# A change to a kernel

A Trainium2 kernel in Tile for eight cores. Each change is traced through the code before it is run; then its result is given, and at the end why.

## The inputs

From the reference program:

~~~python
kernel_name = 'mk_decoder_preln_d1_seqx_r4_d85932'
~~~

The reference program's inputs, by name, type and shape, before any split over the cores:

~~~text
x: bfloat16 [4, 512, 256]
ctx_1024: bfloat16 [4, 64, 256]
L0_attn_query_proj: bfloat16 [16, 16, 256]
L0_attn_key_proj: bfloat16 [16, 16, 256]
L0_attn_value_proj: bfloat16 [16, 64, 256]
L0_attn_output_proj: bfloat16 [256, 16, 64]
L0_xattn_fm_w: bfloat16 [16, 16]
L0_xattn_fm_b: bfloat16 [16]
L0_xattn_fc_w: bfloat16 [256, 512]
L0_xattn_fc_b: bfloat16 [256]
L0_ffn_W_r: bfloat16 [256, 256]
L0_ffn_W_k: bfloat16 [256, 256]
L0_ffn_W_v: bfloat16 [256, 256]
L0_ffn_mu_r: bfloat16 [256]
L0_ffn_mu_k: bfloat16 [256]
~~~

## The kernel

This version passes the check below.

~~~python
import ml_dtypes
import numpy as np
import concourse.bass as bass
from concourse import mybir
from concourse.libnrt import (
    PhysicalAddress,
    get_dma_mask_from_physical,
    logical_to_physical_core_id,
)
F = mybir.ActivationFunctionType
A = mybir.AluOpType
X = mybir.AxisListType.X
BF = mybir.dt.bfloat16
F32 = mybir.dt.float32
HF = mybir.dt.float16
POOL = mybir.EngineType.Pool
B_WO, B_FC, B_WV, B_RK, NB = 0, 8, 12, 14, 22
def input_shard_spec():
    ab = ("core_a", "core_b")
    every = ("core_a", "core_b", "hbm")
    return {
        "x": (ab, None, None),
        "ctx_1024": (ab, None, None),
        "L0_attn_query_proj": (None, "hbm", None),
        "L0_attn_key_proj": ("hbm", None, None),
        "L0_attn_value_proj": ("hbm", None, None),
        "L0_attn_output_proj": (every, None, None),
        "L0_xattn_fc_w": (every, None),
        "L0_ffn_W_r": (every, None),
        "L0_ffn_W_k": (every, None),
        "L0_ffn_W_v": (every, None),
    }
def _peer(arm, rank):
    lg = arm.logical - arm.logical % 8 + rank
    phys = logical_to_physical_core_id(lg % 128, arm.node_id_4, trn_type="TRN2")
    return PhysicalAddress.from_phys(phys), get_dma_mask_from_physical(arm.pa.phys, phys)
def _consts():
    c = np.zeros((128, 128 + 128 + 8 + 4 + 1), np.float32)
    i = np.arange(128)
    c[i, i] = 1.0
    c[:, 128:256] = i[:, None] // 16 == i[None, :] // 16
    c[:, 256:264] = i[:, None] // 16 == np.arange(8)[None, :]
    c[:, 264:268] = ((i[:, None] // 16) % 4 == np.arange(4)[None, :]) / 16.0
    c[:, 268] = np.where(i < 64, 1.0, -1.0)
    sel = np.zeros((16, 1024), np.float32)
    for h in range(16):
        sel[h, 64 * h : 64 * h + 64] = -1.0
    return c.astype(ml_dtypes.bfloat16), sel.astype(ml_dtypes.bfloat16), np.eye(128, dtype=np.float16)
def kernel(tc, ins, outs):
    nc = tc.nc
    out = outs[0]
    cst_np, sel_np, idh_np = _consts()
    cst_d = nc.inline_tensor(cst_np, name="cst_tab")
    sel_d = nc.inline_tensor(sel_np, name="sel_tab")
    idh_d = nc.inline_tensor(idh_np, name="idh_tab")
    ALL = [list(range(8))]
    with (
        tc.sbuf_pool(name="w", bufs=1) as wp,
        tc.sbuf_pool(name="wk", bufs=2) as kp,
        tc.psum_pool(name="px", bufs=1) as px,
        tc.manual_schedule(),
    ):
        def T(shape, dt, name):
            return wp.tile(shape, dt, name=name)
        xn = T([128, 4, 256], BF, "xn")
        cst = T([128, 269], BF, "cst")
        idh_t = T([128, 128], HF, "idh")
        sel = T([16, 1024], BF, "sel")
        wqk = T([128, 2, 256], BF, "wqk")
        wv = T([128, 4, 256], BF, "wv")
        wn = T([32, NB * 128], HF, "wn")
        wrk = T([32, 2, 256], HF, "wrk")
        mub = T([32, 2, 256], HF, "mub")
        fmw = T([16, 16], BF, "fmw")
        fmb_c = T([16, 1], BF, "fmb_c")
        fmb_r = T([1, 16], BF, "fmb_r")
        fcb = T([1, 256], BF, "fcb")
        ctx2 = T([128, 256], BF, "ctx2")
        xw = T([128, 2, 256], BF, "xw")
        g = T([128, 8, 2, 256], BF, "g")
        win = [T([128, 2, 256], HF, f"win{i}") for i in range(4)]
        all_w = T([128, 8, NB * 32], HF, "all_w")
        mine = T([128, NB * 32], HF, "mine")
        hrecv = T([128, 2], HF, "hrecv")
        hsend = T([128, 2], HF, "hsend")
        eps = T([128, 1], F32, "eps")
        ones = T([1, 128], BF, "ones")
        dum = T([128, 1], F32, "dum")
        zer = T([128, 512], BF, "zer")
        xr = ins["x"][0].rearrange("(t p) d -> p t d", p=128)
        nc.sync.dma_start(out=xn[:, 0:2, :], in_=xr[:, 0:2, :])
        nc.scalar.dma_start(out=xn[:, 2:4, :], in_=xr[:, 2:4, :])
        nc.sync.dma_start(out=cst[:], in_=cst_d[:, :])
        nc.scalar.dma_start(out=wqk[:, 1, :], in_=ins["L0_attn_key_proj"].rearrange("h k d -> (h k) d"))
        nc.sync.dma_start(out=wqk[:, 0, :], in_=ins["L0_attn_query_proj"].rearrange("k h d -> h k d"))
        nc.sync.dma_start(out=idh_t[:], in_=idh_d[:, :])
        nc.sync.dma_start(
            out=wv[:],
            in_=ins["L0_attn_value_proj"].rearrange("h v d -> (h v) d").rearrange("(t p) d -> p t d", p=128),
        )
        nc.gpsimd.dma_start(out=wn[:, 0:1024], in_=ins["L0_attn_output_proj"].rearrange("d h v -> d (h v)"))
        nc.gpsimd.dma_start(out=wn[:, 1024:1536], in_=ins["L0_xattn_fc_w"][:, :])
        nc.gpsimd.dma_start(out=wrk[:, 0, :], in_=ins["L0_ffn_W_r"][:, :])
        nc.gpsimd.dma_start(out=wrk[:, 1, :], in_=ins["L0_ffn_W_k"][:, :])
        nc.gpsimd.dma_start(
            out=mub[:, 0, :], in_=ins["L0_ffn_mu_r"].rearrange("(o p) -> o p", o=1).broadcast_to([32, 256])
        )
        nc.gpsimd.dma_start(
            out=mub[:, 1, :], in_=ins["L0_ffn_mu_k"].rearrange("(o p) -> o p", o=1).broadcast_to([32, 256])
        )
        nc.gpsimd.dma_start(out=wn[:, 1536:1792], in_=ins["L0_ffn_W_v"][:, :])
        nc.sync.dma_start(out=ctx2[0:64, :], in_=ins["ctx_1024"][0])
        nc.sync.dma_start(out=ctx2[64:128, :], in_=ins["ctx_1024"][0])
        nc.sync.dma_start(out=fmw[:], in_=ins["L0_xattn_fm_w"][:, :])
        nc.sync.dma_start(out=fmb_c[:], in_=ins["L0_xattn_fm_b"].rearrange("(p o) -> p o", o=1))
        nc.sync.dma_start(out=fmb_r[:], in_=ins["L0_xattn_fm_b"].rearrange("(o p) -> o p", o=1))
        nc.sync.dma_start(out=fcb[:], in_=ins["L0_xattn_fc_b"].rearrange("(o p) -> o p", o=1))
        nc.sync.dma_start(out=sel[:], in_=sel_d[:, :])
        pid = nc.sync.partition_id()
        half = pid & 1
        nc.sync.dma_start(out=xw[:], in_=ins["x"][0, bass.ds(half * 256, 256), :].rearrange("(t p) d -> p t d", p=128))
        ident = cst[:, 0:128]
        idh = idh_t[:]
        bmask = cst[:, 128:256]
        mk4 = cst[:, 264:268]
        nc.vector.memset(zer[:].bitcast(F32), 0.0)
        nc.vector.memset(eps[:], 1e-5)
        nc.scalar.activation(dum[:], eps[:], F.Abs_reciprocal_sqrt)
        nc.vector.memset(hrecv[:], 0.0)
        nc.vector.memset(ones[:], 1.0)
        vs = T([128, 8, 4, 2, 64], HF, "vs")
        for hi in range(2):
            nc.vector.memset(vs[:, hi::2, :, 1 - hi, :].bitcast(F32), 0.0)
        VB = T([128, 8, 2, 33], BF, "VB")
        cc_cm = tc.collective(
            replica_groups=ALL,
            shared_outs=[g[:], hrecv[:], all_w[:]] + [w_[:] for w_ in win],
            sems=8,
        )
        cc = cc_cm.__enter__()
        ps_cm = tc.psum_pool(name="ps", bufs=1)
        pp = ps_cm.__enter__()
        def S(shape=(128, 2, 512), dt=F32, name="s"):
            return pp.tile(list(shape), dt, name=name, tag="s", bufs=3)
        def O(shape=(128, 512), dt=F32, name="o"):
            return pp.tile(list(shape), dt, name=name, tag="o", bufs=1)
        def PX(shape=(128, 512), dt=F32, name="o"):
            return px.tile(list(shape), dt, name=name, tag="x", bufs=1)
        def warm(n, dst, cols=512):
            for _ in range(n):
                nc.tensor.matmul(dst, zer[:, 0:128], zer[:, 0:cols])
        wt = PX(name="wt")
        warm(8, wt[:])
        mv = T([128, 4, 2], F32, "mv")
        rs = T([128, 4], F32, "rs")
        xh = T([128, 4, 256], HF, "xh")
        bn = T([128, 4, 6], F32, "bn")
        wqkT = T([128, 2, 2, 128], HF, "wqkT")
        wvT = T([128, 2, 512], HF, "wvT")
        xT = T([128, 2, 512], HF, "xT")
        def stats(t):
            nc.vector.bn_stats(bn[:, t, :], xn[:, t, :])
        def aggr(t):
            nc.vector.bn_aggr(mv[:, t, :], bn[:, t, :])
            nc.scalar.activation(rs[:, t : t + 1], mv[:, t, 1:2], F.Abs_reciprocal_sqrt, bias=eps[:])
        tpx = [S((128, 512), HF, f"tpx{b}") for b in range(2)]
        def apply(t):
            nc.vector.tensor_scalar(
                xh[:, t, :], xn[:, t, :], mv[:, t, 0:1], rs[:, t : t + 1], op0=A.subtract, op1=A.mult
            )
            for b in range(2):
                nc.tensor.transpose(tpx[b][:, 128 * t : 128 * t + 128], xh[:, t, 128 * b : 128 * b + 128], idh)
        tpw = O((128, 2, 2, 128), BF, "tpw")
        for i in (1, 0):
            for b in range(2):
                nc.tensor.transpose(tpw[:, i, b, :], wqk[:, i, 128 * b : 128 * b + 128], ident)
        stats(0)
        stats(1)
        aggr(0)
        stats(2)
        aggr(1)
        stats(3)
        apply(0)
        aggr(2)
        warm(1, wt[:])
        apply(1)
        aggr(3)
        nc.scalar.copy(wqkT[:], tpw[:])
        nc.scalar.activation(dum[:], rs[:, 3:4], F.Exp, scale=-1.0)
        apply(2)
        apply(3)
        tpv = S((128, 2, 512), BF, "tpv")
        for b in range(2):
            for r in range(4):
                nc.tensor.transpose(tpv[:, b, 128 * r : 128 * r + 128], wv[:, r, 128 * b : 128 * b + 128], ident)
        nc.vector.tensor_copy(xT[:, 0, :], tpx[0][:])
        nc.vector.tensor_copy(xT[:, 1, :], tpx[1][:])
        warm(1, wt[:])
        def hmask(h):
            return cst[:, 256 + h : 257 + h].broadcast_to([128, 512])
        qT = T([128, 512], HF, "qT")
        kT = T([128, 512], HF, "kT")
        kM = [T([128, 512], HF, f"kM{i}") for i in range(8)]
        pk_, pq_ = O(name="pk_"), S((128, 512), F32, name="pq_")
        for i, dst in ((1, pk_), (0, pq_)):
            for b in range(2):
                nc.tensor.matmul(dst[:], wqkT[:, i, b, :], xT[:, b, :], start=b == 0, stop=b == 1)
        for b in range(2):
            nc.vector.tensor_copy(wvT[:, b, :], tpv[:, b, :])
        nc.vector.tensor_tensor(kM[0][:], pk_[:], hmask(0), op=A.mult)
        nc.scalar.mul(qT[:], pq_[:], 0.25)
        nc.scalar.copy(kT[:], pk_[:])
        def emit_kM(h):
            nc.gpsimd.tensor_tensor(kM[h][:], kT[:], hmask(h), op=A.mult)
        vN = T([128, 4, 8, 64], HF, "vN")
        def emit_v(t):
            vv = PX(name="vv") if t in (0, 3) else S((128, 512), F32, "vv") if t == 1 else O(name="vv")
            for b in range(2):
                nc.tensor.matmul(
                    vv[:], xT[:, b, 128 * t : 128 * t + 128], wvT[:, b, :], start=b == 0, stop=b == 1
                )
            dst = vN[:, t].rearrange("p h v -> p (h v)")
            nc.scalar.copy(dst, vv[:])
        def wsl(blk):
            return all_w[:, :, 32 * blk : 32 * blk + 32]
        WK = T([128, 2, 2, 256], HF, "WK")
        def emit_w_fold():
            wab = wn[:, B_RK * 128 :].rearrange("p (a i c) -> p a i c", a=2, i=2)
            nc.gpsimd.tensor_tensor(wab[:, 0], wrk[:], mub[:], op=A.mult)
            nc.gpsimd.tensor_tensor(wab[:, 1], wrk[:], wab[:, 0], op=A.subtract)
        def emit_w_pack():
            tw = PX((128, NB, 32), HF, "tw")
            for j in range(NB):
                nc.tensor.transpose(tw[:, j, :], wn[:, 128 * j : 128 * j + 128], idh[0:32, 0:32])
            nc.scalar.copy(mine[:], tw[:].rearrange("p a b -> p (a b)"))
            cc.remote_dma_broadcast_einops(all_w[:], mine[:], remote_sem=cc.sems[7], repeat="R p f -> S p R f")
        def emit_w_land():
            cc.wait_inc(cc.sems[7], 16, acquire=[all_w[:]])
            for ab in range(2):
                for c in range(2):
                    nc.gpsimd.tensor_copy(
                        WK[:, ab, c, :].rearrange("p (r j) -> p r j", r=8), wsl(B_RK + 4 * ab + 2 + c)
                    )
        B2 = T([128, 2, 2, 64], HF, "B2")
        bcol = T([128, 1], F32, "bcol")
        sgn = T([128, 1], F32, "sgn")
        KB = T([128, 4, 4, 64], BF, "KB")
        ctxT = T([128, 2, 128], HF, "ctxT")
        KT = T([128, 4, 64], BF, "KT")
        R16 = T([16, 8, 16], BF, "R16")
        FM = T([16, 8, 16], BF, "FM")
        br = T([1, 16, 16], BF, "br")
        def emit_ctx0():
            nc.gpsimd.tensor_copy(sgn[:], cst[:, 268:269])
            nc.gpsimd.memset(VB[:], 0.0)
            nc.gpsimd.memset(VB[0:64, :, 0, 32:33], 1.0)
            nc.gpsimd.memset(VB[64:128, :, 1, 32:33], 1.0)
            nc.gpsimd.tensor_copy(R16[:], ident[0:16, 0:16].unsqueeze(1).broadcast_to([16, 8, 16]))
            nc.gpsimd.tensor_copy(FM[:], fmw[:].unsqueeze(1).broadcast_to([16, 8, 16]))
            nc.gpsimd.tensor_copy(br[:], fmb_r[:].unsqueeze(1).broadcast_to([1, 16, 16]))
        def emit_ctx1():
            pc = PX((128, 256), F32, "pc")
            r16 = R16[:].rearrange("p a b -> p (a b)")
            nc.tensor.matmul(pc[:, 0:128], FM[:].rearrange("p a b -> p (a b)"), r16)
            nc.tensor.matmul(pc[:, 128:129], r16, fmb_c[:])
            for s in range(2):
                nc.vector.scalar_tensor_tensor(
                    B2[:, :, s, :], pc[:, 0:128].rearrange("p (g e) -> p g e", g=2), 1.0 - 2 * s,
                    bmask.rearrange("p (g e) -> p g e", g=2), op0=A.mult, op1=A.mult,
                )
            nc.vector.tensor_tensor(bcol[:], pc[:, 128:129], sgn[:], op=A.mult)
            tw = PX((128, 2, 128), BF, "tw")
            for b in range(2):
                nc.tensor.transpose(tw[:, b, :], ctx2[:, 128 * b : 128 * b + 128], ident)
            nc.vector.tensor_copy(ctxT[:], tw[:])
        def emit_ctx2():
            zc = PX((128, 512), F32, "zc")
            for gq in range(4):
                nc.tensor.matmul(
                    zc[:, 256 + 64 * gq : 320 + 64 * gq], B2[:, gq % 2].rearrange("p s e -> p (s e)"),
                    ctxT[:, gq // 2, 0:64],
                )
            for b in range(2):
                zb = zc[:, 128 * b : 128 * b + 128]
                nc.tensor.matmul(zb, ones[:], br[:].rearrange("p a b -> p (a b)")[:, 0:128], start=True, stop=False)
                nc.tensor.matmul(
                    zb.rearrange("p (g e) -> p g e", g=2), ctxT[:, b, :], B2[:, :, 0, :], start=False, stop=True
                )
            nc.scalar.activation(KT[:].rearrange("p g k -> p (g k)"), zc[:, 256:512], F.Exp, bias=bcol[:])
            zv = zc[:, 0:256].rearrange("p (i h e) -> p i h e", i=8, h=2)
            for h in range(2):
                rows = slice(64 * h, 64 * h + 64)
                nc.scalar.activation(VB[rows, :, h, 0:16], zv[rows, :, h, :], F.Exp)
                nc.scalar.activation(VB[rows, :, h, 16:32], zv[rows, :, h, :], F.Exp, scale=-1.0)
        def emit_kb(gq):
            nc.gpsimd.tensor_tensor(
                KB[:, gq],
                KT[:, gq, :].unsqueeze(1).broadcast_to([128, 4, 64]),
                mk4.unsqueeze(2).broadcast_to([128, 4, 64]),
                op=A.mult,
            )
        sums = T([128, 8, 4], F32, "sums")
        rec = T([128, 8, 4], F32, "rec")
        nmx = T([128, 8, 4], F32, "nmx")
        E = [kp.tile([128, 4, 512], HF, name=f"E{i}", tag=f"E{i}", bufs=1) for i in range(3)]
        sc = {}
        def emit_S(gi):
            h, m2 = gi // 2, gi % 2
            sc[gi] = S(name="sc")
            for j in range(2):
                m = 2 * m2 + j
                nc.tensor.matmul(sc[gi][:, j, :], kM[h][:, 128 * m : 128 * m + 128], qT[:])
        def emit_max(gi):
            h, m2 = gi // 2, gi % 2
            nc.vector.tensor_reduce(nmx[:, h, 2 * m2 : 2 * m2 + 2], sc[gi][:], op=A.max, axis=X, negate=True)
        def emit_exp(gi):
            h, m2 = gi // 2, gi % 2
            for j in range(2):
                m = 2 * m2 + j
                nc.scalar.activation(
                    E[h % 3][:, m, :], sc[gi][:, j, :], F.Exp, bias=nmx[:, h, m : m + 1],
                    accum_out=sums[:, h, m : m + 1],
                )
        def emit_vs(h, eng, ms=slice(0, 4)):
            n = ms.stop - ms.start
            nc.vector.reciprocal(rec[:, h, ms], sums[:, h, ms])
            eng.tensor_tensor(
                vs[:, h, ms, h % 2, :], vN[:, ms, h, :], rec[:, h, ms].unsqueeze(2).broadcast_to([128, n, 64]),
                op=A.mult,
            )
        po = [None]
        def emit_AV(h, ms=(0, 1, 2, 3)):
            hi = h % 2
            if hi == 0 and ms[0] == 0:
                po[0] = O(name="po")
            for m in ms:
                nc.tensor.matmul(
                    po[0][:], vs[:, h, m].rearrange("p a v -> p (a v)"), E[h % 3][:, m, :],
                    start=hi == 0 and m == 0, stop=hi == 1 and m == 3,
                )
        def emit_send(i):
            oT = kp.tile([128, 512], HF, name="oT")
            if i < 3:
                nc.vector.tensor_copy(oT[:], po[0][:])
            else:
                nc.vector.tensor_copy(oT[:, 0:256], po[0][:, 0:256])
                nc.scalar.copy(oT[:, 256:512], po[0][:, 256:512])
            for arm in tc.SwitchCoreId([POOL]):
                me = arm.logical % 8
                q = me % 2
                pa, mask = _peer(arm, me ^ 1)
                assert mask == 0xFFFF
                cc.remote_dma_fused(
                    [
                        bass.RemoteDMATransfer(
                            dma_engine_mask=mk,
                            src=oT[:, 256 * hf : 256 * hf + 256],
                            dst=bass.Dst(win[i][:, q, :], rid=to.rid, pnc=to.pnc, write_sem=cc.sems[i].sem),
                        )
                        for mk, hf, to in ((0x00FF, 1 - q, pa), (0xFF00, q, arm.pa))
                    ]
                )
        def emit_recv(i):
            cc.wait_inc(cc.sems[i], 16, acquire=[win[i][:]])
        emit_kM(1)
        emit_kM(2)
        emit_kM(3)
        emit_w_fold()
        emit_v(0)
        emit_v(1)
        emit_S(0)
        emit_max(0)
        emit_S(1)
        emit_max(1)
        emit_v(2)
        emit_v(3)
        for gi in range(16):
            h = gi // 2
            if gi + 2 < 16:
                emit_S(gi + 2)
            if gi == 15:
                emit_vs(7, nc.vector, slice(0, 2))
            if gi % 2 == 0 and h > 0:
                emit_vs(h - 1, nc.gpsimd if h != 7 else nc.vector)
                if 4 <= h + 3 < 8:
                    emit_kM(h + 3)
            if gi % 4 == 2 and gi > 2:
                emit_send((gi - 6) // 4)
            emit_exp(gi)
            if gi + 2 < 16:
                emit_max(gi + 2)
            if gi % 2 == 1 and h > 0:
                emit_AV(h - 1)
            if gi == 15:
                emit_AV(7, (0, 1))
            if gi == 0:
                wt_ = PX(name="wt")
                warm(4, wt_[:])
            elif gi == 3:
                emit_ctx0()
            elif gi == 5:
                emit_w_pack()
            elif gi == 7:
                emit_ctx1()
            elif gi == 9:
                emit_ctx2()
                emit_kb(0)
                emit_kb(1)
            elif gi == 11:
                emit_kb(2)
                emit_kb(3)
            elif gi == 12:
                emit_w_land()
            elif gi == 15:
                emit_recv(0)
                emit_recv(1)
        emit_vs(7, nc.vector, slice(2, 4))
        nc.scalar.activation(dum[:], sums[:, 7, 3:4], F.Abs_reciprocal_sqrt)
        emit_AV(7, (2, 3))
        emit_send(3)
        emit_recv(2)
        emit_recv(3)
        ps_cm.__exit__(None, None, None)
        pq_cm = tc.psum_pool(name="pq", bufs=1)
        pq = pq_cm.__enter__()
        x1 = {
            1: px.tile([128, 256], F32, name="x1b", tag="x", bufs=1),
            0: pq.tile([128, 256], F32, name="x1a", tag="xa", bufs=1),
        }
        for t in (1, 0):
            nc.tensor.matmul(x1[t][:], ident, xw[:, t, :], start=True, stop=False, skip_group_check=True)
        for i in range(4):
            for t in (1, 0):
                for q in range(2):
                    nc.tensor.matmul(
                        x1[t][:].rearrange("p (r j) -> p r j", r=8),
                        win[i][:, q, 128 * t : 128 * t + 128], wsl(B_WO + 4 * q + i),
                        start=False, stop=(i == 3 and q == 1), skip_group_check=True,
                    )
        def S2(shape, dt, name):
            return pq.tile(list(shape), dt, name=name, tag="s2", bufs=2)
        def O2(shape, dt, name):
            return pq.tile(list(shape), dt, name=name, tag="o2", bufs=2)
        TT = (1, 0)
        def layernorm(dst):
            mv_ = kp.tile([128, 2, 2], F32, name="mvp")
            rs_ = kp.tile([128, 2], F32, name="rsp")
            bn_ = kp.tile([128, 2, 6], F32, name="bnp")
            for t in TT:
                nc.vector.bn_stats(bn_[:, t, :], x1[t][:])
                nc.vector.bn_aggr(mv_[:, t, :], bn_[:, t, :])
                nc.scalar.activation(rs_[:, t : t + 1], mv_[:, t, 1:2], F.Abs_reciprocal_sqrt, bias=eps[:])
            for t in TT:
                nc.vector.tensor_scalar(
                    dst[t][:], x1[t][:], mv_[:, t, 0:1], rs_[:, t : t + 1], op0=A.subtract, op1=A.mult
                )
            return rs_
        xq = [T([128, 256], HF, f"xq{t}") for t in range(2)]
        rs2 = layernorm(xq)
        nc.scalar.activation(dum[:], rs2[:, 0:1], F.Exp, scale=-1.0)
        Q, sn, st, mxT, ET, mx, qTt = {}, {}, {}, {}, {}, {}, {}
        sn[1] = S2((128, 4, 256), F32, "sn")
        warm(6, sn[1][:, 0:2, :].rearrange("p a b -> p (a b)"))
        for t in TT:
            tq = O2((128, 2, 128), HF, "tq")
            for b in range(2):
                nc.tensor.transpose(tq[:, b, :], xq[t][:, 128 * b : 128 * b + 128], idh)
            qTt[t] = kp.tile([128, 2, 128], HF, name="qTt")
            nc.vector.tensor_copy(qTt[t][:], tq[:])
        for t in TT:
            zq = O2((128, 4, 128), F32, "zq")
            for gq in range(4):
                nc.tensor.matmul(zq[:, gq, :], B2[:, gq % 2].rearrange("p s e -> p (s e)"), qTt[t][:, gq // 2, :])
            Q[t] = kp.tile([128, 4, 128], BF, name="Q")
            nc.scalar.activation(Q[t][:], zq[:], F.Exp, bias=bcol[:])
        sn[0] = S2((128, 4, 256), F32, "sn")
        for t in TT:
            for gq in range(4):
                nc.tensor.matmul(sn[t][:, gq, :], Q[t][:, gq, :], KB[:, gq].rearrange("p h k -> p (h k)"))
            nc.tensor.matmul(x1[t][:], ones[:], fcb[:], start=False, stop=False, skip_group_check=True)
            mx[t] = kp.tile([128, 16], BF, name="mx")
            nc.vector.tensor_reduce(mx[t][:], sn[t][:].rearrange("p g (h k) -> p (g h) k", k=64), op=A.max, axis=X)
        wt = O2((128, 512), F32, "wt2")
        warm(3, wt[:])
        for t in TT:
            tm = O2((16, 128), BF, "tm")
            nc.tensor.transpose(tm[:], mx[t][:], ident)
            mxT[t] = kp.tile([16, 128], BF, name="mxT")
            nc.scalar.copy(mxT[t][:], tm[:])
            st[t] = S2((128, 8, 128), F32, "st")
            for i in range(8):
                c = 128 * (i % 2)
                nc.tensor.matmul(
                    st[t][:, i, :], KB[:, i // 2].rearrange("p h k -> p (h k)")[:, c : c + 128], Q[t][:, i // 2, :],
                    start=i % 4 == 0, stop=False, skip_group_check=True,
                )
            for i in range(8):
                nc.tensor.matmul(
                    st[t][:, i, :], sel[:, 128 * i : 128 * i + 128], mxT[t][:], start=False, stop=True,
                    skip_group_check=True,
                )
            ET[t] = kp.tile([128, 8, 128], BF, name="ET")
            nc.scalar.activation(ET[t][:], st[t][:], F.Exp)
        for t in TT:
            u = S2((128, 2, 512), F32, "u")
            for i in range(8):
                c = 66 * (i % 4)
                nc.tensor.matmul(
                    u[:, i // 4, c : c + 66], ET[t][:, i, :], VB[:, i].rearrange("p h f -> p (h f)"),
                    start=True, stop=True, skip_group_check=True,
                )
            ru = kp.tile([128, 2, 8], F32, name="ru")
            ob = kp.tile([128, 2, 8, 32], BF, name="ob")
            uv = u[:, :, 0:264].rearrange("p b (h f) -> p b h f", f=33)
            nc.vector.reciprocal(ru[:], uv[:, :, :, 32])
            obf = ob[:].rearrange("p b h f -> p (b h f)")
            oTt = kp.tile([128, 4, 128], BF, name="oTt")
            for b in range(2):
                nc.vector.tensor_tensor(
                    ob[:, b], uv[:, b, :, 0:32], ru[:, b].unsqueeze(2).broadcast_to([128, 8, 32]), op=A.mult
                )
                to = O2((128, 2, 128), BF, "to")
                for c in range(2):
                    nc.tensor.transpose(to[:, c, :], obf[:, 256 * b + 128 * c : 256 * b + 128 * c + 128], ident)
                nc.scalar.copy(oTt[:, 2 * b : 2 * b + 2, :], to[:])
            for c in range(4):
                nc.tensor.matmul(
                    x1[t][:].rearrange("p (r j) -> p r j", r=8), oTt[:, c, :], wsl(B_FC + c),
                    start=False, stop=c == 3, skip_group_check=True,
                )
        nc.scalar.activation(dum[:], ET[0][:, 0, 0:1], F.Abs_reciprocal_sqrt, bias=eps[:])
        rs3 = layernorm(xq)
        nc.scalar.activation(dum[:], rs3[:, 0:1], F.Tanh)
        xp = T([128, 2, 257], HF, "xp")
        kt = S2((128, 2, 2, 128), F32, "kt")
        rn = S2((128, 2, 256), F32, "rn")
        for t in TT:
            tq = O2((128, 2, 128), HF, "tq")
            for b in range(2):
                nc.tensor.transpose(tq[:, b, :], xq[t][:, 128 * b : 128 * b + 128], idh)
            nc.vector.tensor_copy(xp[:, :, 1 + 128 * t : 129 + 128 * t], tq[:])
            if t == 1:
                nc.vector.tensor_copy(hsend[:], tq[:, :, 127])
                for arm in tc.SwitchCoreId([POOL]):
                    me = arm.logical % 8
                    if me % 2 == 0:
                        pa, mask = _peer(arm, me ^ 1)
                        cc.remote_dma(
                            hrecv[:], hsend[:], remote_sem=cc.sems[4], pid=pa.pnc, routing_id=pa.rid,
                            dma_engine_mask=mask,
                        )
                    else:
                        cc.wait_inc(cc.sems[4], 16, acquire=[hrecv[:]])
        nc.vector.tensor_copy(xp[:, :, 0], hrecv[:])
        y = T([128, 2, 256], BF, "y")
        for t in TT:
            cur = slice(1 + 128 * t, 129 + 128 * t)
            prv = slice(128 * t, 128 + 128 * t)
            for d in range(2):
                n = 0
                for ab, sl in ((0, cur), (1, prv)):
                    for c in range(2):
                        nc.tensor.matmul(
                            kt[:, t, d, :], WK[:, ab, c, 128 * d : 128 * d + 128], xp[:, c, sl],
                            start=n == 0, stop=n == 3,
                        )
                        n += 1
            n = 0
            for ab, sl in ((0, cur), (1, prv)):
                for c in range(2):
                    nc.tensor.matmul(
                        rn[:, t, :].rearrange("p (r j) -> p r j", r=8), xp[:, c, sl], wsl(B_RK + 4 * ab + c),
                        start=n == 0, stop=n == 3,
                    )
                    n += 1
            kr = kp.tile([128, 2, 128], F32, name="kr")
            nc.scalar.activation(kr[:], kt[:, t], F.Relu, scale=0.5**0.5)
            ka = kp.tile([128, 2, 128], BF, name="ka")
            nc.scalar.activation(ka[:], kr[:], F.Square)
            th = kp.tile([128, 256], F32, name="th")
            nc.scalar.activation(th[:], rn[:, t, :], F.Tanh, scale=0.5)
            kv = O2((128, 256), F32, "kv")
            for d in range(2):
                nc.tensor.matmul(
                    kv[:].rearrange("p (r j) -> p r j", r=8), ka[:, d, :], wsl(B_WV + d), start=d == 0, stop=d == 1
                )
            tmp = kp.tile([128, 256], F32, name="tmp")
            nc.vector.scalar_tensor_tensor(tmp[:], th[:], 1.0, kv[:], op0=A.add, op1=A.mult)
            nc.vector.tensor_tensor(y[:, t, :], tmp[:], x1[t][:], op=A.add)
            for arm in tc.SwitchCoreId([POOL]):
                me = arm.logical % 8
                pa, mask = _peer(arm, 0)
                cc.remote_dma(
                    g[:, me, t, :], y[:, t, :], remote_sem=cc.sems[5 + t], pid=pa.pnc, routing_id=pa.rid,
                    dma_engine_mask=mask,
                )
        for t in TT:
            for arm in tc.SwitchCoreId([POOL, mybir.EngineType.SP]):
                me = arm.logical % 8
                if me == 0:
                    tot = 0
                    for r in range(8):
                        src, _ = _peer(arm, r)
                        tot += bin(get_dma_mask_from_physical(src.phys, arm.pa.phys)).count("1")
                    cc.wait_inc(cc.sems[5 + t], tot, acquire=[g[:, :, t, :]])
                    nc.sync.dma_start(
                        out=out.rearrange("b (h t p) d -> p (b h) t d", h=2, p=128)[:, :, t, :], in_=g[:, :, t, :]
                    )
        pq_cm.__exit__(None, None, None)
        cc_cm.__exit__(None, None, None)
~~~

## The check

Each version is built for the chip and then run in the instruction-level simulator with its race detector on. The run must end, and the outputs must be finite and agree with the reference within bounds. A version can fail by a data race, a semaphore race, a deadlock, NaN or inf, wrong values, a read of memory that it has not written, or a refusal by the build. The simulator fills memory that was never written with NaN and refuses most reads of bytes that still belong to an earlier tile. Tile gives a tile its slot at its first write; tiles of one tag take their slots in the order in which the code first writes them, while other ready work may be reordered; a deadlock over slots is found when the kernel is built. The race detector takes semaphore waits and drains, with what follows from them, as order. Queue order serves between TensorE's matmuls and transposes, except in the row-tile case below; on another engine it does not order a compute instruction's write after an earlier compute instruction's read, whatever the distance. It also counts as data races, when nothing orders them, two engines on one PSUM bank and 32-partition quadrant, reads included; two matmuls from different row tiles of one tiling mode into one bank and quadrant; and two Pool instructions in which different Q7 cores both read or both write the same 16 partitions, the cores being counted from each operand's start partition. A wait on an engine's compute instruction covers its earlier compute instructions. Most reads of SBUF or PSUM bytes last written under another tensor's name are refused, padding included.

## Change 1, to the kernel above

~~~diff
--- before.py
+++ after.py
@@ -228,11 +228,13 @@
             wab = wn[:, B_RK * 128 :].rearrange("p (a i c) -> p a i c", a=2, i=2)
             nc.gpsimd.tensor_tensor(wab[:, 0], wrk[:], mub[:], op=A.mult)
             nc.gpsimd.tensor_tensor(wab[:, 1], wrk[:], wab[:, 0], op=A.subtract)
-        def emit_w_pack():
-            tw = PX((128, NB, 32), HF, "tw")
+        tws = {}
+        def emit_w_pack0():
+            tws["w"] = PX((128, NB, 32), HF, "tw")
             for j in range(NB):
-                nc.tensor.transpose(tw[:, j, :], wn[:, 128 * j : 128 * j + 128], idh[0:32, 0:32])
-            nc.scalar.copy(mine[:], tw[:].rearrange("p a b -> p (a b)"))
+                nc.tensor.transpose(tws["w"][:, j, :], wn[:, 128 * j : 128 * j + 128], idh[0:32, 0:32])
+        def emit_w_pack1():
+            nc.scalar.copy(mine[:], tws["w"][:].rearrange("p a b -> p (a b)"))
             cc.remote_dma_broadcast_einops(all_w[:], mine[:], remote_sem=cc.sems[7], repeat="R p f -> S p R f")
         def emit_w_land():
             cc.wait_inc(cc.sems[7], 16, acquire=[all_w[:]])
@@ -258,23 +260,27 @@
             nc.gpsimd.tensor_copy(R16[:], ident[0:16, 0:16].unsqueeze(1).broadcast_to([16, 8, 16]))
             nc.gpsimd.tensor_copy(FM[:], fmw[:].unsqueeze(1).broadcast_to([16, 8, 16]))
             nc.gpsimd.tensor_copy(br[:], fmb_r[:].unsqueeze(1).broadcast_to([1, 16, 16]))
-        def emit_ctx1():
-            pc = PX((128, 256), F32, "pc")
+        def emit_ctx_t0():
+            tws["c"] = PX((128, 2, 128), BF, "tw")
+            for b in range(2):
+                nc.tensor.transpose(tws["c"][:, b, :], ctx2[:, 128 * b : 128 * b + 128], ident)
+        def emit_ctx_t1():
+            nc.vector.tensor_copy(ctxT[:], tws["c"][:])
+        def emit_ctx_b0():
+            pc = tws["b"] = PX((128, 256), F32, "pc")
             r16 = R16[:].rearrange("p a b -> p (a b)")
             nc.tensor.matmul(pc[:, 0:128], FM[:].rearrange("p a b -> p (a b)"), r16)
             nc.tensor.matmul(pc[:, 128:129], r16, fmb_c[:])
+        def emit_ctx_b1():
+            pc = tws["b"]
             for s in range(2):
                 nc.vector.scalar_tensor_tensor(
                     B2[:, :, s, :], pc[:, 0:128].rearrange("p (g e) -> p g e", g=2), 1.0 - 2 * s,
                     bmask.rearrange("p (g e) -> p g e", g=2), op0=A.mult, op1=A.mult,
                 )
             nc.vector.tensor_tensor(bcol[:], pc[:, 128:129], sgn[:], op=A.mult)
-            tw = PX((128, 2, 128), BF, "tw")
-            for b in range(2):
-                nc.tensor.transpose(tw[:, b, :], ctx2[:, 128 * b : 128 * b + 128], ident)
-            nc.vector.tensor_copy(ctxT[:], tw[:])
-        def emit_ctx2():
-            zc = PX((128, 512), F32, "zc")
+        def emit_ctx_z0():
+            zc = tws["z"] = PX((128, 512), F32, "zc")
             for gq in range(4):
                 nc.tensor.matmul(
                     zc[:, 256 + 64 * gq : 320 + 64 * gq], B2[:, gq % 2].rearrange("p s e -> p (s e)"),
@@ -286,6 +292,8 @@
                 nc.tensor.matmul(
                     zb.rearrange("p (g e) -> p g e", g=2), ctxT[:, b, :], B2[:, :, 0, :], start=False, stop=True
                 )
+        def emit_ctx_z1():
+            zc = tws["z"]
             nc.scalar.activation(KT[:].rearrange("p g k -> p (g k)"), zc[:, 256:512], F.Exp, bias=bcol[:])
             zv = zc[:, 0:256].rearrange("p (i h e) -> p i h e", i=8, h=2)
             for h in range(2):
@@ -393,17 +401,26 @@
                 emit_AV(h - 1)
             if gi == 15:
                 emit_AV(7, (0, 1))
-            if gi == 0:
+            if gi in (0, 1, 2, 3):
                 wt_ = PX(name="wt")
-                warm(4, wt_[:])
-            elif gi == 3:
+                warm((4, 1, 1, 1)[gi], wt_[:])
+            if gi == 3:
                 emit_ctx0()
+            elif gi == 4:
+                emit_w_pack0()
             elif gi == 5:
-                emit_w_pack()
+                emit_w_pack1()
+            elif gi == 6:
+                emit_ctx_t0()
             elif gi == 7:
-                emit_ctx1()
+                emit_ctx_t1()
+                emit_ctx_b0()
+            elif gi == 8:
+                emit_ctx_b1()
             elif gi == 9:
-                emit_ctx2()
+                emit_ctx_z0()
+            elif gi == 10:
+                emit_ctx_z1()
                 emit_kb(0)
                 emit_kb(1)
             elif gi == 11:
@@ -442,29 +459,34 @@
         def O2(shape, dt, name):
             return pq.tile(list(shape), dt, name=name, tag="o2", bufs=2)
         TT = (1, 0)
-        def layernorm(dst):
-            mv_ = kp.tile([128, 2, 2], F32, name="mvp")
-            rs_ = kp.tile([128, 2], F32, name="rsp")
-            bn_ = kp.tile([128, 2, 6], F32, name="bnp")
-            for t in TT:
-                nc.vector.bn_stats(bn_[:, t, :], x1[t][:])
-                nc.vector.bn_aggr(mv_[:, t, :], bn_[:, t, :])
-                nc.scalar.activation(rs_[:, t : t + 1], mv_[:, t, 1:2], F.Abs_reciprocal_sqrt, bias=eps[:])
-            for t in TT:
-                nc.vector.tensor_scalar(
-                    dst[t][:], x1[t][:], mv_[:, t, 0:1], rs_[:, t : t + 1], op0=A.subtract, op1=A.mult
-                )
-            return rs_
-        xq = [T([128, 256], HF, f"xq{t}") for t in range(2)]
-        rs2 = layernorm(xq)
-        nc.scalar.activation(dum[:], rs2[:, 0:1], F.Exp, scale=-1.0)
-        Q, sn, st, mxT, ET, mx, qTt = {}, {}, {}, {}, {}, {}, {}
+        mv_ = {t: T([128, 2], F32, f"mvp{t}") for t in TT}
+        rs_ = {t: T([128, 1], F32, f"rsp{t}") for t in TT}
+        bn_ = {t: T([128, 6], F32, f"bnp{t}") for t in TT}
+        xq = {t: T([128, 256], HF, f"xq{t}") for t in TT}
+        def ln_stats(t):
+            nc.vector.bn_stats(bn_[t][:], x1[t][:])
+            nc.vector.bn_aggr(mv_[t][:], bn_[t][:])
+            nc.scalar.activation(rs_[t][:], mv_[t][:, 1:2], F.Abs_reciprocal_sqrt, bias=eps[:])
+        def ln_apply(t):
+            nc.vector.tensor_scalar(xq[t][:], x1[t][:], mv_[t][:, 0:1], rs_[t][:], op0=A.subtract, op1=A.mult)
+        def tr_x(t):
+            tq = O2((128, 2, 128), HF, "tq")
+            for b in range(2):
+                nc.tensor.transpose(tq[:, b, :], xq[t][:, 128 * b : 128 * b + 128], idh)
+            return tq
+        def fill(n):
+            w_ = O2((128, 512), F32, "wt2")
+            warm(n, w_[:])
+        Q, sn, st, mxT, ET, mx, qTt, u, ob, oTt = ({} for _ in range(10))
         sn[1] = S2((128, 4, 256), F32, "sn")
         warm(6, sn[1][:, 0:2, :].rearrange("p a b -> p (a b)"))
         for t in TT:
-            tq = O2((128, 2, 128), HF, "tq")
-            for b in range(2):
-                nc.tensor.transpose(tq[:, b, :], xq[t][:, 128 * b : 128 * b + 128], idh)
+            ln_stats(t)
+        for t in TT:
+            ln_apply(t)
+        nc.scalar.activation(dum[:], rs_[0][:], F.Exp, scale=-1.0)
+        for t in TT:
+            tq = tr_x(t)
             qTt[t] = kp.tile([128, 2, 128], HF, name="qTt")
             nc.vector.tensor_copy(qTt[t][:], tq[:])
         for t in TT:
@@ -473,20 +495,21 @@
                 nc.tensor.matmul(zq[:, gq, :], B2[:, gq % 2].rearrange("p s e -> p (s e)"), qTt[t][:, gq // 2, :])
             Q[t] = kp.tile([128, 4, 128], BF, name="Q")
             nc.scalar.activation(Q[t][:], zq[:], F.Exp, bias=bcol[:])
+        for t in TT:
+            nc.tensor.matmul(x1[t][:], ones[:], fcb[:], start=False, stop=False, skip_group_check=True)
         sn[0] = S2((128, 4, 256), F32, "sn")
         for t in TT:
             for gq in range(4):
                 nc.tensor.matmul(sn[t][:, gq, :], Q[t][:, gq, :], KB[:, gq].rearrange("p h k -> p (h k)"))
-            nc.tensor.matmul(x1[t][:], ones[:], fcb[:], start=False, stop=False, skip_group_check=True)
             mx[t] = kp.tile([128, 16], BF, name="mx")
             nc.vector.tensor_reduce(mx[t][:], sn[t][:].rearrange("p g (h k) -> p (g h) k", k=64), op=A.max, axis=X)
-        wt = O2((128, 512), F32, "wt2")
-        warm(3, wt[:])
-        for t in TT:
+        fill(2)
+        def emit_tm(t):
             tm = O2((16, 128), BF, "tm")
             nc.tensor.transpose(tm[:], mx[t][:], ident)
             mxT[t] = kp.tile([16, 128], BF, name="mxT")
-            nc.scalar.copy(mxT[t][:], tm[:])
+            nc.vector.tensor_copy(mxT[t][:], tm[:])
+        def emit_st_kb(t):
             st[t] = S2((128, 8, 128), F32, "st")
             for i in range(8):
                 c = 128 * (i % 2)
@@ -494,6 +517,7 @@
                     st[t][:, i, :], KB[:, i // 2].rearrange("p h k -> p (h k)")[:, c : c + 128], Q[t][:, i // 2, :],
                     start=i % 4 == 0, stop=False, skip_group_check=True,
                 )
+        def emit_st_sel(t):
             for i in range(8):
                 nc.tensor.matmul(
                     st[t][:, i, :], sel[:, 128 * i : 128 * i + 128], mxT[t][:], start=False, stop=True,
@@ -501,43 +525,52 @@
                 )
             ET[t] = kp.tile([128, 8, 128], BF, name="ET")
             nc.scalar.activation(ET[t][:], st[t][:], F.Exp)
-        for t in TT:
-            u = S2((128, 2, 512), F32, "u")
+        emit_tm(1)
+        emit_st_kb(1)
+        emit_tm(0)
+        emit_st_sel(1)
+        emit_st_kb(0)
+        emit_st_sel(0)
+        fill(1)
+        for t in TT:
+            u[t] = S2((128, 2, 512), F32, "u")
             for i in range(8):
                 c = 66 * (i % 4)
                 nc.tensor.matmul(
-                    u[:, i // 4, c : c + 66], ET[t][:, i, :], VB[:, i].rearrange("p h f -> p (h f)"),
+                    u[t][:, i // 4, c : c + 66], ET[t][:, i, :], VB[:, i].rearrange("p h f -> p (h f)"),
                     start=True, stop=True, skip_group_check=True,
                 )
+        for t in TT:
             ru = kp.tile([128, 2, 8], F32, name="ru")
-            ob = kp.tile([128, 2, 8, 32], BF, name="ob")
-            uv = u[:, :, 0:264].rearrange("p b (h f) -> p b h f", f=33)
+            ob[t] = kp.tile([128, 2, 8, 32], BF, name="ob")
+            uv = u[t][:, :, 0:264].rearrange("p b (h f) -> p b h f", f=33)
             nc.vector.reciprocal(ru[:], uv[:, :, :, 32])
-            obf = ob[:].rearrange("p b h f -> p (b h f)")
-            oTt = kp.tile([128, 4, 128], BF, name="oTt")
             for b in range(2):
                 nc.vector.tensor_tensor(
-                    ob[:, b], uv[:, b, :, 0:32], ru[:, b].unsqueeze(2).broadcast_to([128, 8, 32]), op=A.mult
-                )
+                    ob[t][:, b], uv[:, b, :, 0:32], ru[:, b].unsqueeze(2).broadcast_to([128, 8, 32]), op=A.mult
+                )
+        for t in TT:
+            obf = ob[t][:].rearrange("p b h f -> p (b h f)")
+            oTt[t] = kp.tile([128, 4, 128], BF, name="oTt")
+            for b in range(2):
                 to = O2((128, 2, 128), BF, "to")
                 for c in range(2):
                     nc.tensor.transpose(to[:, c, :], obf[:, 256 * b + 128 * c : 256 * b + 128 * c + 128], ident)
-                nc.scalar.copy(oTt[:, 2 * b : 2 * b + 2, :], to[:])
+                if t == 1:
+                    nc.scalar.copy(oTt[t][:, 2 * b : 2 * b + 2, :], to[:])
+                else:
+                    nc.vector.tensor_copy(oTt[t][:, 2 * b : 2 * b + 2, :], to[:])
             for c in range(4):
                 nc.tensor.matmul(
-                    x1[t][:].rearrange("p (r j) -> p r j", r=8), oTt[:, c, :], wsl(B_FC + c),
+                    x1[t][:].rearrange("p (r j) -> p r j", r=8), oTt[t][:, c, :], wsl(B_FC + c),
                     start=False, stop=c == 3, skip_group_check=True,
                 )
-        nc.scalar.activation(dum[:], ET[0][:, 0, 0:1], F.Abs_reciprocal_sqrt, bias=eps[:])
-        rs3 = layernorm(xq)
-        nc.scalar.activation(dum[:], rs3[:, 0:1], F.Tanh)
+        nc.scalar.activation(dum[:], oTt[1][:, 0, 0:1], F.Abs_reciprocal_sqrt, bias=eps[:])
         xp = T([128, 2, 257], HF, "xp")
-        kt = S2((128, 2, 2, 128), F32, "kt")
-        rn = S2((128, 2, 256), F32, "rn")
-        for t in TT:
-            tq = O2((128, 2, 128), HF, "tq")
-            for b in range(2):
-                nc.tensor.transpose(tq[:, b, :], xq[t][:, 128 * b : 128 * b + 128], idh)
+        y = T([128, 2, 256], BF, "y")
+        kr_, ff = {}, {}
+        def emit_xp(t):
+            tq = tr_x(t)
             nc.vector.tensor_copy(xp[:, :, 1 + 128 * t : 129 + 128 * t], tq[:])
             if t == 1:
                 nc.vector.tensor_copy(hsend[:], tq[:, :, 127])
@@ -551,38 +584,35 @@
                         )
                     else:
                         cc.wait_inc(cc.sems[4], 16, acquire=[hrecv[:]])
-        nc.vector.tensor_copy(xp[:, :, 0], hrecv[:])
-        y = T([128, 2, 256], BF, "y")
-        for t in TT:
-            cur = slice(1 + 128 * t, 129 + 128 * t)
-            prv = slice(128 * t, 128 + 128 * t)
-            for d in range(2):
-                n = 0
-                for ab, sl in ((0, cur), (1, prv)):
-                    for c in range(2):
+        def emit_kr(t):
+            ff[t] = S2((128, 2, 512), F32, "ff")
+            sl = (slice(1 + 128 * t, 129 + 128 * t), slice(128 * t, 128 + 128 * t))
+            for ab in range(2):
+                for c in range(2):
+                    for d in range(2):
                         nc.tensor.matmul(
-                            kt[:, t, d, :], WK[:, ab, c, 128 * d : 128 * d + 128], xp[:, c, sl],
-                            start=n == 0, stop=n == 3,
+                            ff[t][:, 0, 128 * d : 128 * d + 128], WK[:, ab, c, 128 * d : 128 * d + 128],
+                            xp[:, c, sl[ab]], start=ab + c + d == 0, stop=ab == 1 and c == 1, skip_group_check=True,
                         )
-                        n += 1
-            n = 0
-            for ab, sl in ((0, cur), (1, prv)):
+            for ab in range(2):
                 for c in range(2):
                     nc.tensor.matmul(
-                        rn[:, t, :].rearrange("p (r j) -> p r j", r=8), xp[:, c, sl], wsl(B_RK + 4 * ab + c),
-                        start=n == 0, stop=n == 3,
+                        ff[t][:, 1, 0:256].rearrange("p (r j) -> p r j", r=8), xp[:, c, sl[ab]],
+                        wsl(B_RK + 4 * ab + c), start=ab + c == 0, stop=ab + c == 2,
                     )
-                    n += 1
-            kr = kp.tile([128, 2, 128], F32, name="kr")
-            nc.scalar.activation(kr[:], kt[:, t], F.Relu, scale=0.5**0.5)
+            kr_[t] = kp.tile([128, 256], F32, name="kr")
+            nc.scalar.activation(kr_[t][:], ff[t][:, 0, 0:256], F.Relu, scale=0.5**0.5)
             ka = kp.tile([128, 2, 128], BF, name="ka")
-            nc.scalar.activation(ka[:], kr[:], F.Square)
+            nc.scalar.activation(ka[:].rearrange("p d n -> p (d n)"), kr_[t][:], F.Square)
+            kr_[t] = ka
+        def emit_out(t):
             th = kp.tile([128, 256], F32, name="th")
-            nc.scalar.activation(th[:], rn[:, t, :], F.Tanh, scale=0.5)
+            nc.scalar.activation(th[:], ff[t][:, 1, 0:256], F.Tanh, scale=0.5)
             kv = O2((128, 256), F32, "kv")
             for d in range(2):
                 nc.tensor.matmul(
-                    kv[:].rearrange("p (r j) -> p r j", r=8), ka[:, d, :], wsl(B_WV + d), start=d == 0, stop=d == 1
+                    kv[:].rearrange("p (r j) -> p r j", r=8), kr_[t][:, d, :], wsl(B_WV + d),
+                    start=d == 0, stop=d == 1,
                 )
             tmp = kp.tile([128, 256], F32, name="tmp")
             nc.vector.scalar_tensor_tensor(tmp[:], th[:], 1.0, kv[:], op0=A.add, op1=A.mult)
@@ -594,6 +624,18 @@
                     g[:, me, t, :], y[:, t, :], remote_sem=cc.sems[5 + t], pid=pa.pnc, routing_id=pa.rid,
                     dma_engine_mask=mask,
                 )
+        ln_stats(1)
+        ln_apply(1)
+        ln_stats(0)
+        emit_xp(1)
+        nc.scalar.activation(dum[:], rs_[0][:], F.Tanh)
+        ln_apply(0)
+        emit_kr(1)
+        emit_xp(0)
+        nc.vector.tensor_copy(xp[:, :, 0], hrecv[:])
+        emit_out(1)
+        emit_kr(0)
+        emit_out(0)
         for t in TT:
             for arm in tc.SwitchCoreId([POOL, mybir.EngineType.SP]):
                 me = arm.logical % 8
~~~

### Trace

1. The hunks in order.
 - `emit_w_pack` splits into `emit_w_pack0` and `emit_w_pack1`. They touch `tws["w"]` in px tag "x" (one buffer), `mine`, `all_w` and `sems[7]`.
 - The context code splits into `emit_ctx_t0/t1/b0/b1/z0/z1`, through `tws["c"]`, `tws["b"]` and `tws["z"]`, all tag "x". It writes `ctxT`, `B2`, `bcol`, `KT` and `VB`.
 - The `gi` schedule gains warm-ups at 1, 2 and 3 and places the split parts at 4 to 10.
 - `layernorm` becomes `ln_stats`, `ln_apply` and `tr_x`, with `mv_`, `rs_`, `bn_` and `xq` as per-t tiles. `fill` uses tag "o2".
 - The `fcb` matmuls move ahead of the `sn` loop. `tm`, `st`, `ET`, `u`, `ob` and `oTt` are reordered, with some copies moved to VectorE.
 - The final FFN splits into `emit_xp`, `emit_kr` and `emit_out`. One "s2" tile `ff[t]` replaces `kt` and `rn`, with new start flags, and the call order is new.

2. Tag "x", one slot. From the `gi` loop on, the writes come as wt at gi 0 to 3, tw at 4, ctx tw at 6, pc at 7, zc at 9, and finally `x1[1]`. Does any first write come before the last reader of the previous holder has been emitted? The reader of tw is `nc.scalar.copy(mine[:], ...)` at 5, before 6. The ctx tw is read by `emit_ctx_t1` at 7, which precedes `emit_ctx_b0` in the same branch. pc is read at 8 and zc is written at 9. zc is read at 10, long before `x1[1]`. No cycle of slots forms.

3. Producers for these parts. `R16`, `FM` and `br` are written by `emit_ctx0` at gi 3 and first read at 7. `B2` and `bcol` are written at 8, then read at 9 and 10. `ctxT` is written at 7 and read at 9. `KT` is written at 10 just before `emit_kb(0)`. `VB` gets its memset at 3 and its exponentials at 10. `mine` is written immediately before the broadcast on `sems[7]`, and `emit_w_land` still waits at 12. All are written before being read.

4. Layernorm. `bn_[t]`, `mv_[t]`, `rs_[t]` and `xq[t]` are each written whole by the calls that precede their use. The second round reuses them, and its writes follow the readers of the first round in code, so Tile's access history orders them. The operands are PSUM `x1[t]` into SBUF on VectorE, with one PSUM input: legal. `dum` reads `rs_[0]` after `ln_stats(0)`.

5. Slots of "s2" (two buffers of two banks). The first writes run sn1, sn0, st1, st0, u1, u0, ff1, ff0. st1 takes the slot of sn1, whose last reader, the `mx[1]` reduce, is emitted earlier. st0 likewise needs `mx[0]`. u1 needs the `ET[1]` activation, which is in `emit_st_sel(1)`. u0 needs `ET[0]`. ff1 needs the `ob[1]` reads of `u[1]`, and ff0 those of `u[0]`; both precede. Banks: 1 (x) + 1 (xa) + 4 (s2) + 2 (o2) = 8, the same as before and exactly the eight that exist.

6. Slots of "o2". tq1, tq0, zq1, zq0, wt2, tm1, tm0, wt2, four `to`, tq1, tq0, kv, kv. Each tile's readers are emitted before the second tile after it, and wt2 has no reader. The new `nc.vector.tensor_copy(mxT[t][:], tm[:])` takes one PSUM input of bf16 into SBUF, which is allowed.

7. Moving `fcb`: `start=False` into `x1[t]`, after the first `ln_apply`. The bits were set by the `ident` matmul with start=True, so it adds. The next `x1` readers come in the last section. Order against `ln_apply` is a tile dependency. Nothing is lost.

8. New flags in `emit_kr`. Within bank 0 of `ff[t]`, `start=ab + c + d == 0` holds only for ab=0, c=0, d=0. That clears the written bits of the whole bank and writes columns 0 to 127. The next, d=1, goes to columns 128 to 255 without start. The Trainium skill's PSUM page says a matmul without the flag overwrites where the bit is clear, so this overwrites; later ones add. In bank 1 the group starts at ab=c=0 and stops at ab=c=1. The arithmetic is the same as before. The activation then reads columns 0 to 255 only, all of them written.

9. The order at the end, by hand on `xp`, [128, 2, 257] fp16. The calls run `ln_stats(1)`, `ln_apply(1)`, `ln_stats(0)`, `emit_xp(1)`, dum, `ln_apply(0)`, `emit_kr(1)`, `emit_xp(0)`, the `xp[:, :, 0]` copy, `emit_out(1)`, `emit_kr(0)`, `emit_out(0)`.
 `emit_xp(t)` writes `xp[:, :, 1 + 128 * t : 129 + 128 * t]`. For t=1 that is columns 129 to 256; for t=0, columns 1 to 128. Column 0 comes from `hrecv`.
 `emit_kr(1)` forms `sl = (slice(129, 257), slice(128, 256))`. The first is columns 129 to 256, all written by `emit_xp(1)`. The second is columns 128 to 255.
 Who writes column 128 before that read? Only `emit_xp(0)` does, and it is emitted after `emit_kr(1)`.

10. Could Tile turn this round? Its dependencies follow the code's order, so the later write to column 128 becomes a write after the read and waits for it. The read at ab=1, both c, in `ff[1]` columns and again as the stationary operand `xp[:, c, sl[ab]]`, therefore comes first on every schedule. `xp` is a wp tile under its own name, allocated once; nothing else writes it, and there is no memset. In the original both `tq` copies stood in a loop ahead of all these matmuls.

11. Consequence. Column 128 is unwritten memory when the matmul reads it, filled with NaN. It would enter row 0 of token tile 1 through `kr` and `th`, and then reach `y` and `g`. `emit_kr(0)` reads columns 1 to 128 and 0 to 127 after all of them are written, so tile 0 is sound.

12. Remaining places. `emit_out(1)` reads `kr_[1]`, which is `ka` by then, and `ff[1]` bank 1, each written. `hsend` and `hrecv` keep their send and wait inside `emit_xp(1)`, ahead of the `xp[:, :, 0]` copy.

13. Weighing. Slots, banks, flags and semaphores close. One fault is certain on every schedule: `emit_kr(1)` reads `xp` column 128 before `emit_xp(0)` writes it. The forecast is failure on that read of never-written memory; a report of the resulting NaN is the nearest alternative, and a race is unlikely since Tile orders the pair.

Verdict before the run: it reads memory that it has not written, or goes out of bounds (chance of passing: 3 in 100).

### Result

The version read memory that it had not written, or went out of bounds.

~~~text
concourse.bass_interp.WorkerFailure: Worker process crashed during simulation: 1 (exit code 1), 2 (exit code 1), 3 (exit code 1), 4 (exit code 1), 5 (exit code 1), 6 (exit code 1), 7 (exit code 1), 8 (exit code 1)
Worker 1 raised RuntimeError: Attempt to read data for sbuf tensor xp_2782 (id: 98) accessed memory that's partially uninitialized
(The other workers' errors are in this exception's `raised`, and on stderr.)
~~~

## Trying a fix

Step 9 found it: the tensor `xp_2782` is `xp`, and the unwritten part that `emit_kr(1)` reads is column 128, left to the later `emit_xp(0)`. The call must follow `emit_xp(0)`. Column 0 is already filled before `emit_kr(0)`, its only reader.

~~~diff
--- before.py
+++ after.py
@@ -631,6 +631,6 @@
         nc.scalar.activation(dum[:], rs_[0][:], F.Tanh)
         ln_apply(0)
+        emit_xp(0)
         emit_kr(1)
-        emit_xp(0)
         nc.vector.tensor_copy(xp[:, :, 0], hrecv[:])
         emit_out(1)
~~~

With the swap, columns 1 to 256 of `xp` are written before `emit_kr(1)` reads 128 to 256, and `emit_kr(0)` still follows the column 0 copy. The "o2" order stays tq1, tq0, kv, kv and the "s2" order ff1, ff0, so no slot changes hands differently. What remains is a fault in the lines after this read that the stop hid; their flags, written columns and waits appear sound, so a pass is likely. Chance of passing: 91 in 100.

The patched version passed the check.

The run confirms that swapping the two calls clears the refused read and that nothing later in the program fails the check; the patched version was not run on a chip. The patch cures the fault. It gives up one overlap of the change: the matmuls of `emit_kr(1)` on columns 129 to 256 no longer come before `emit_xp(0)`. Splitting `emit_kr` by `ab` could keep it.

## Why change 1 failed

Tile keeps dependencies in code order, so a column that only a later call writes is unwritten at every earlier read, on any schedule. The column and the order of the calls come from the code; the message names only the tensor.

The first kernel was protected because its loop ran both `tq` copies, and the `hrecv` copy followed that loop, before any of these matmuls.

A chip would be harmed too, by the code's order: it would multiply whatever bytes lay in that column into row 0 of tile 1.

The trace in hindsight. The forecast was right. Steps 9 and 10 decided it, and both hold: the columns counted on `xp`, and the point that the dependency follows code order. One detail in step 3 is false, without effect on the verdict: it puts the first read of `br` at 7 with those of `R16` and `FM`, but `br` is first read by `emit_ctx_z0` at 9. The result settles the choice in step 13 between a refused read and a reported NaN: the read is refused first. The patched version also shows that the slots, the new start flags and the earlier `fcb` matmuls pass the check; they stand there unchanged.

To carry over. When a loop over tiles is interleaved so that one tile's matmuls run before the next tile's copy, list the columns each shifted slice reads and check that the call writing the boundary column is emitted earlier.
